# A change to a kernel

A Trainium2 kernel in raw Bass. Each change is traced through the code before it is run; then its result is given, and at the end why.

## The inputs

From the reference program:

~~~python
kernel_name = 'mk_conv_seq_d2_conv_nchw128_9ff37a'
~~~

The reference program's inputs, by name, type and shape:

~~~text
x: float32 [16, 128, 56, 56]
L0_conv_pos_w: float32 [128, 1, 3, 3]
L0_conv_pos_b: float32 [128]
L0_conv_ln1_g: float32 [128]
L0_conv_ln1_b: float32 [128]
L0_conv_qkv_w: float32 [128, 384]
L0_conv_qkv_b: float32 [384]
L0_conv_lepe_w: float32 [128, 1, 5, 5]
L0_conv_lepe_b: float32 [128]
L0_conv_wo_w: float32 [128, 128]
L0_conv_wo_b: float32 [128]
L0_conv_ln2_g: float32 [128]
L0_conv_ln2_b: float32 [128]
L0_conv_mlp_w1: float32 [128, 384]
L0_conv_mlp_b1: float32 [384]
L0_conv_mlp_w2: float32 [384, 128]
L0_conv_mlp_b2: float32 [128]
L1_conv_conv_w: float32 [128, 128, 3, 3]
L1_conv_conv_b: float32 [128]
L1_conv_gn_w: float32 [128]
L1_conv_gn_b: float32 [128]
L1_conv_in_proj_w: float32 [64, 16]
L1_conv_conv1d_w: float32 [32, 1, 4]
L1_conv_conv1d_b: float32 [32]
L1_conv_x_proj_w: float32 [33, 32]
L1_conv_dt_proj_w: float32 [32, 1]
L1_conv_dt_proj_b: float32 [32]
L1_conv_A_log: float32 [32, 16]
L1_conv_D: float32 [32]
L1_conv_out_proj_w: float32 [16, 32]
~~~

## The kernel

This version passes the check below. Parts that the changes do not touch are left out, as marked.

~~~python
from contextlib import ExitStack
import concourse.bass as bass
from concourse import mybir
FP32 = mybir.dt.float32
BF16 = mybir.dt.bfloat16
U32 = mybir.dt.uint32
ALU = mybir.AluOpType
ACT = mybir.ActivationFunctionType
AXX = mybir.AxisListType.X
IMGS, C, H, W = 16, 128, 56, 56
PIX = H * W
NWIN, WS = 7, 8
WPIX = WS * WS
P2 = NWIN * NWIN
STRIP = WS * W
HEADS, HD, TOPK = 4, 32, 4
SCALE = float(C) ** -0.5
MLP = 3
POS_TAPS, LEPE_TAPS = 9, 25
T, K, DI, NS, G = 8, 16, 32, 16, 4
# ... lines 21 to 23 left out
ONE = 1
TOK = T * C
HALF = NS // 2
NB = IMGS // G
EPS_LN, EPS_GN = 1e-6, 1e-5
_V = {}
def _columns():
    at = 0
    for name, n in (("pos_w", 9), ("pos_b", 1), ("g1", 1), ("b1", 1), ("qkv_b", 3), ("lepe_w", 25), ("lepe_b", 1),
                    ("wo_b", 1), ("g2", 1), ("b2", 1), ("mb1", 3), ("mb2", 1), ("conv_b", 1), ("gn_w", 1), ("gn_b", 1),
                    ("c1b", 1), ("dtb", 1), ("D", 1), ("alog", NS), ("headmask", 4), ("rowmask", 2)):
        _V[name] = (at, n)
        at += n
    return at
NV = _columns()
def layer0(nc, d, x3_dram, ys_dram):
    ctx = ExitStack()
    with ctx:
        def sb(name, shape, dt=FP32):
            return ctx.enter_context(nc.sbuf_tensor(name, shape, dt))
        sems = []
# ... lines 45 to 62 stand in the diff
        xpad = sb("xpad", [C, H + 2, W + 2])
        x1 = sb("x1", [C, H, W])
        qs = sb("qs", [C, P2, WPIX])
        ks = sb("ks", [C, P2 * WPIX])
# ... lines 67 to 74 stand in the diff
        lnv = sb("lnv", [C, STRIP])
        rstd = sb("rstd", [C, 2, STRIP])
        xn = sb("xn", [C, 2, NWIN, WPIX])
        xw = sb("xw", [C, P2])
        qw = sb("qw", [C, 2, P2])
        lg = sb("lg", [P2, P2])
# ... lines 81 to 103 stand in the diff
        s_cen = sem("s_cen")
        s_sq = sem("s_sq")
        s_var = sem("s_var")
# ... lines 107 to 111 left out
        s_qk = sem("s_qk")
        s_v = sem("s_v")
        s_xw = sem("s_xw")
        s_qw = sem("s_qw")
        s_qwe = sem("s_qwe")
# ... lines 117 to 124 stand in the diff
        s_ri = sem("s_ri")
# ... lines 126 to 137 stand in the diff
        s_h = sem("s_h")
        s_g = sem("s_g")
        s_y2 = sem("s_y2")
# ... lines 141 to 145 left out
        s_x3o = sem("s_x3o")
        s_yso = sem("s_yso")
        def v(name, i=0, n=1, rows=slice(None)):
# ... lines 149 to 172 stand in the diff
            sp.dma_start(wconv[:, :, :], d["conv_w"]).then_inc(s_w, 16)
            sp.wait_ge(s_zero, ONE + 1)
            def load(image):
                sp.dma_start(xpad[:, 1:H + 1, 1:W + 1],
                             d["x"][bass.ds(image, 1)].rearrange("a c h w -> c (a h) w")).then_inc(s_x, 16)
            load(0)
            with sp.Fori(0, NB) as bq:
                with sp.Fori(0, G) as bg:
                    b = bq * G + bg
                    sp.wait_ge(s_top, ONE + 3 * (b + 1))
                    sp.dma_start(ixrow[0:1, :].rearrange("a (p k) -> a p k", k=TOPK), ix8[:, 0:TOPK]
                                 ).then_inc(s_ix, 16)
# ... lines 185 to 204 stand in the diff
            sp.wait_ge(s_x3o, ONE + 16 * IMGS)
            sp.wait_ge(s_x, ONE + 16 * (IMGS + 1))
        @block.gpsimd
        def _(pool):
            for x in sems:
                pool.sem_inc(x, ONE)
            nc.gpsimd.memset(vpad[:, :, :], 0.0)
            nc.gpsimd.memset(ysb[:, :], 0.0)
# ... lines 213 to 259 stand in the diff
            act.wait_ge(s_w, ONE + 16 * N_W)
            act.wait_ge(s_fold, ONE + 1)
            for j in range(3):
                nc.scalar.activation(fb[:, j:j + 1], bank[0][:, j:j + 1], ACT.Identity, bias=v("qkv_b", j))
            for j in range(3):
# ... lines 265 to 270 stand in the diff
                nc.scalar.activation(sq[:, s % 2], bank[s % 2][:, 0:STRIP], ACT.Square).then_inc(s_sq, 1)
                act.wait_ge(s_var, ONE + n)
                nc.scalar.activation(lnv[:, :], bank[2][:, 0:STRIP], ACT.Ln, bias=epsc[:, 0:1]).then_inc(s_ln, 1)
                act.wait_ge(s_ln, ONE + n)
# ... lines 275 to 298 stand in the diff
                    act.preload_act_table_set("natural_log_exp_and_others")
                    norm(b, 0, 0)
                    for s in range(SN):
                        if s + 1 < SN:
# ... lines 303 to 309 stand in the diff
                    act.wait_ge(s_qw, ONE + 2 * b + 2)
# ... lines 311 to 334 stand in the diff
                        act.wait_ge(s_x3, ONE + b * SN + s + 1)
                        nc.scalar.activation(x3pad[:, 1 + WS * s:1 + WS * (s + 1), 1:W + 1],
                                             x1[:, WS * s:WS * (s + 1), :], ACT.Copy).then_inc(s_pad, 1)
                    for s in range(SN):
                        for j in range(MLP):
# ... lines 340 to 342 left out
                            nc.scalar.activation(hid[:, s % 2, j], bank[3 + j][:, 0:STRIP], ACT.Gelu,
                                                 bias=fb[:, 3 + j:4 + j]).then_inc(s_g, 1)
# ... lines 345 to 349 left out
                    for s in range(SN):
                        act.wait_ge(s_cv, ONE + b * SN + s + 1)
                        p = bank[s % 2]
                        at = s * STRIP
# ... lines 354 to 356 left out
                        if n < STRIP:
                            nc.scalar.activation(ysb[up, 0:WPIX], p[lo, n:STRIP], ACT.Identity,
                                                 bias=v("conv_b", rows=lo))
                        nc.scalar.activation(ysb[up, WPIX + at:WPIX + at + STRIP], p[up, 0:STRIP], ACT.Identity,
                                             bias=v("conv_b", rows=up)).then_inc(s_ys, 1)
                    act.wait_ge(s_ys, ONE + SN * (b + 1))
                    act.dma_start(ys_dram[bass.ds(bq, 1), :, :, bass.ds(bg, 1), :].rearrange("q j c g p -> c (q j g) p"),
# ... lines 364 to 366 left out
        def _(dve):
            dve.wait_ge(s_w, ONE + 16 * N_W)
            dve.wait_ge(s_fold, ONE + 1)
            nc.vector.tensor_scalar(out=wqkv[:, :], in0=wqkv[:, :], scalar1=v("g1"), scalar2=None, op0=ALU.mult)
            nc.vector.tensor_scalar(out=w1[:, :], in0=w1[:, :], scalar1=v("g2"), scalar2=None, op0=ALU.mult)
            nc.vector.tensor_scalar(out=wc1[:, :], in0=v("pos_w", 4), scalar1=1.0, scalar2=None, op0=ALU.add
                                    ).then_inc(s_prep, 1)
# ... lines 374 to 422 stand in the diff
                    dve.wait_ge(s_x, ONE + 16 * (b + 1))
                    dve.wait_ge(s_x3o, ONE + 16 * b)
                    dve.wait_ge(s_pad, ONE + SN * b)
                    nc.vector.tensor_scalar(out=x1[:, :, :], in0=xpad[:, 1:H + 1, 1:W + 1], scalar1=wc1[:, 0:1],
                                            scalar2=v("pos_b"), op0=ALU.mult, op1=ALU.add).then_inc(s_pos, 1)
                    n = 1
                    for k, (dy, dx) in enumerate(PTAPS):
                        if (dy, dx) == (0, 0):
                            continue
                        dve.wait_ge(s_pos, ONE + b * POS_TAPS + n)
                        nc.vector.scalar_tensor_tensor(
                            out=x1[:, :, :], in0=xpad[:, 1 + dy:1 + dy + H, 1 + dx:1 + dx + W],
                            scalar=v("pos_w", k), in1=x1[:, :, :], op0=ALU.mult, op1=ALU.add).then_inc(s_pos, 1)
# ... lines 436 to 438 left out
                    def normalise(s):
# ... lines 440 to 442 left out
                        nc.vector.tensor_tensor(out=xn[:, s % 2].rearrange("c w (y x) -> c w y x", y=WS),
                                                in0=by_window(bank[s % 2][:, 0:STRIP]), in1=by_window(rstd[:, s % 2]),
                                                op=ALU.mult).then_inc(s_xn, 1)
                    normalise(0)
                    for s in range(SN):
# ... lines 448 to 450 left out
                        nc.vector.tensor_reduce(out=xw[:, NWIN * s:NWIN * (s + 1)], in_=xn[:, s % 2], axis=AXX,
                                                op=ALU.add).then_inc(s_xw, 1)
                        dve.wait_ge(s_q, ONE + b * 3 * SN + 3 * s + 3)
                        nc.vector.tensor_scalar(
                            out=vpad[:, 2 + WS * s:2 + WS * (s + 1), 2:2 + W].rearrange("c y (w x) -> c w y x", x=WS),
                            in0=bank[5][:, 0:STRIP].rearrange("c (w y x) -> c w y x", w=NWIN, y=WS),
                            scalar1=fb[:, 2:3], scalar2=None, op0=ALU.add).then_inc(s_v, 1)
                        for j, (w0, w1_) in enumerate(((0, 4), (4, 7))):
                            dve.wait_ge(s_vt, ONE + b * 2 * SN + 2 * s + j + 1)
                            nc.vector.tensor_copy(vt[:, (NWIN * s + w0) * C:(NWIN * s + w1_) * C],
                                                  bank[6 + j][0:WPIX, 0:(w1_ - w0) * C]).then_inc(s_v, 1)
                    dve.wait_ge(s_lg, ONE + b + 1)
                    nc.vector.tensor_copy(lg[:, :], bank[0][0:P2, 128:128 + P2]).then_inc(s_top, 1)
                    dve.wait_ge(s_top, ONE + 3 * b + 1)
                    dve.sem_inc(s_gate, 1)
                    nc.vector.max(out=mx8[:, :], in_=lg[:, :]).then_inc(s_top, 1)
                    dve.wait_ge(s_top, ONE + 3 * b + 2)
                    dve.wait_ge(s_ix, ONE + 16 * b)
# ... lines 469 to 489 stand in the diff
                        nc.vector.scalar_tensor_tensor(out=xs, in0=bank[6 + s % 2][:, 0:STRIP], scalar=v("wo_b"),
                                                       in1=xs, op0=ALU.add, op1=ALU.add).then_inc(s_x2, 1)
                    residual(0)
                    residual(1)
                    for s in range(SN):
# ... lines 495 to 497 left out
                        nc.vector.tensor_tensor(out=xn2[:, NWIN * s:NWIN * (s + 1), :].rearrange("c w k -> c (w k)"),
                                                in0=bank[s % 2][:, 0:STRIP], in1=rstd[:, s % 2], op=ALU.mult
                                                ).then_inc(s_xn2, 1)
                    for s in range(SN):
# ... lines 502 to 504 left out
                        nc.vector.scalar_tensor_tensor(out=xs, in0=bank[6 + s % 2][:, 0:STRIP], scalar=v("mb2"),
                                                       in1=xs, op0=ALU.add, op1=ALU.add).then_inc(s_x3, 1)
        @block.tensor
        def _(pe):
            pe.wait_ge(s_w, ONE + 16 * N_W)
# ... lines 510 to 514 left out
            pe.wait_ge(s_fb, ONE + 1)
# ... lines 516 to 518 left out
            with pe.Fori(0, NB) as bq:
                with pe.Fori(0, G) as bg:
# ... lines 521 to 540 left out
                    for s in range(SN):
# ... lines 542 to 545 left out
                        for j in range(3):
                            if s == 0:
                                pe.wait_ge(s_g, ONE + b * MLP * SN)
                            elif j < 2:
                                pe.wait_ge(s_qk, ONE + b * 2 * SN + 2 * (s - 1) + j + 1)
                            else:
                                pe.wait_ge(s_v, ONE + b * 3 * SN + 3 * (s - 1) + 1)
# ... lines 553 to 556 left out
                        for j, (w0, w1_) in enumerate(((0, 4), (4, 7))):
                            if s == 0:
                                pe.wait_ge(s_x3, ONE + b * SN)
                            else:
                                pe.wait_ge(s_v, ONE + b * 3 * SN + 3 * (s - 1) + 2 + j)
                            for w in range(w0, w1_):
                                m = nc.tensor.matmul(bank[6 + j][0:WPIX, (w - w0) * C:(w - w0 + 1) * C],
# ... lines 564 to 566 left out
                    for j in range(2):
                        nc.tensor.matmul(bank[0][:, 64 * j:64 * j + P2], wqkv[:, j * C:(j + 1) * C], xw[:, :],
                                         start=True, stop=True).then_inc(s_qw, 1)
# ... lines 570 to 638 stand in the diff
                    for s in range(SN):
                        if s + 2 < SN:
# ... lines 641 to 672 left out
def sequences(nc, d, ys_dram, xr_dram):
    ctx = ExitStack()
    with ctx:
        def sb(name, shape, dt=FP32):
            return ctx.enter_context(nc.sbuf_tensor("b_" + name, shape, dt))
        sems = []
        def sem(name):
            sems.append(ctx.enter_context(nc.semaphore("b_" + name)))
            return sems[-1]
# ... lines 682 to 687 left out
        vec = sb("vec", [C, NV])
        ident = sb("ident", [C, C])
# ... lines 690 to 705 left out
        sp_ = sb("sp", [C, TOK])
# ... lines 707 to 720 left out
        s_w = sem("w")
# ... lines 722 to 744 left out
        s_use = sem("use")
# ... lines 746 to 752 left out
        s_o = sem("o")
        s_oe = sem("oe")
        s_os = sem("os")
        def v(name, i=0, n=1):
            at = _V[name][0] + i
            return vec[:, at:at + n]
        N_W = 10
# ... lines 760 to 762 left out
        DIRECT = (0, 2, 4)
        SLOTS = (("p", 0), ("p", 1), ("p", 2), ("b", 0), ("b", 1), ("b", 2), ("b", 3), ("b", 4), ("p", 3), ("b", 5),
# ... lines 765 to 800 left out
        def _(sp):
            for dst, src in ((vec, "vecs"), (ident, "ident"), (wx, "wx"), (wz, "wz"), (wdt, "xp_dt"), (dtw, "dt_w"),
                             (wbc, "xp_bc"), (wout, "w_out"), (pickf, "pick")):
                sp.dma_start(dst[:, :], d[src]).then_inc(s_w, 16)
            sp.dma_start(wtap[:, :, :], d["taps"]).then_inc(s_w, 16)
            def load(n):
                sp.dma_start(yc[:, :, :], ys_dram[bass.ds(n, 1)].rearrange("a c g p -> c (a g) p")).then_inc(s_yc, 16)
# ... lines 808 to 834 left out
        def _(pool):
            for x in reversed(sems):
                pool.sem_inc(x, ONE)
            def products(n, h):
# ... lines 839 to 841 left out
                for q, i in enumerate(POOLED):
                    pool.wait_ge(s_ce, copied(n, h, q))
                    now = hh[:, half, i, :]
# ... lines 845 to 853 left out
        def _(act):
# ... lines 855 to 867 left out
            def turned(n):
                act.wait_ge(s_t, ONE + n + 1)
                nc.scalar.activation(yT[:, :, :].rearrange("c q m -> c (q m)"), misc[0][:, :], ACT.Copy).then_inc(s_te, 1)
            def copy_c(n, h, q):
                slot = SLOTS.index(("p", q))
# ... lines 873 to 892 left out
            def part(n, h, dst, ready, done):
# ... lines 894 to 915 left out
            def decay(n, h, states):
# ... lines 917 to 920 left out
                for i in states:
                    nc.scalar.activation(dA[:, h, i, :], dt[:, C:TOK], ACT.Exp,
                                         scale=negA[:, HALF * h + i:HALF * h + i + 1]).then_inc(s_a, 1)
# ... lines 924 to 944 left out
            def body(n, par):
                first, more = is_first(n), before_end(n, 1)
# ... lines 947 to 989 left out
        def _(dve):
# ... lines 991 to 1015 left out
            def states_in(n, h, i):
                slot = SLOTS.index(("b", i))
# ... lines 1018 to 1022 left out
            def states_out(n, h, q):
                slot = SLOTS.index(("d", q))
                now = hh[:, 1 - h, DIRECT[q], :]
                dve.wait_ge(s_rep, made(n, h, slot))
                nc.vector.tensor_tensor(out=now, in0=rep[slot % 2][:, :], in1=now, op=ALU.mult).then_inc(s_use, 1)
            def recur(n, h, between):
                dve.wait_ge(s_a, ONE + NS * n + HALF * (h + 1))
                dve.wait_ge(s_use, all_b(n, h))
                for j in range(STEPS):
# ... lines 1032 to 1034 left out
                    now = hh[:, h, :, C * t:C * (t + 1)]
# ... lines 1036 to 1069 left out
        def _(pe):
# ... lines 1071 to 1073 left out
            def turn(n):
# ... lines 1075 to 1117 left out
            def repeat(n, par, h, s):
# ... lines 1119 to 1130 left out
                if prior:
                    at, was = (n, h), prior[-1]
                elif is_first(n) and h == 0:
                    at = None
                else:
                    at = (n, 0) if h == 1 else (n - 1, 1)
# ... lines 1137 to 1154 left out
            def add(n, h, i):
# ... lines 1156 to 1186 left out
            def body(n, par):
                first, more = is_first(n), before_end(n, 1)
# ... lines 1189 to 1248 left out
def normalise(nc, d, x3_dram, xr_dram, out):
    ctx = ExitStack()
    with ctx:
        def sb(name, shape, dt=FP32):
            return ctx.enter_context(nc.sbuf_tensor("c_" + name, shape, dt))
        sems = []
        def sem(name):
            sems.append(ctx.enter_context(nc.semaphore("c_" + name)))
            return sems[-1]
        red = [ctx.enter_context(nc.psum_tensor(f"c_red{i}", [C, 2], FP32)) for i in range(2)]
        S = 2
        vec = sb("vec", [C, NV])
# ... lines 1261 to 1272 left out
        s_gate = sem("gate")
        s_w = sem("w")
# ... lines 1275 to 1277 left out
        s_m = sem("m")
# ... lines 1279 to 1283 left out
        def v(name):
            return vec[:, _V[name][0]:_V[name][0] + 1]
        N_W, LOADS, STATS = 2, 6, 9
# ... lines 1287 to 1409 left out
    vecs = np.concatenate([cols[n] for n in _V], axis=1)
    w_in = a[L1 + "in_proj_w"]
    wx, wz = np.zeros((2, G, K, G, DI), f32), np.zeros((2, G, K, G, DI), f32)
    taps = np.zeros((5, 2, G, K, G, DI), f32)
# ... lines 1414 to 1436 left out
    rows = np.arange(C) % 64 // 16
# ... lines 1438 to 1457 left out
~~~

## The check

Each version is built for the chip and then run in the instruction-level simulator with its race detector on. The run must end, and the outputs must be finite and agree with the reference within bounds. A version can fail by a data race, a semaphore race, a deadlock, NaN or inf, wrong values, a read of memory that it has not written, or a refusal by the build. The simulator fills memory that was never written with NaN and refuses most reads of bytes that still belong to an earlier tile.

## Change 1, to the kernel above

~~~diff
--- before.py
+++ after.py
@@ -45,18 +45,23 @@
         def sem(name):
             sems.append(ctx.enter_context(nc.semaphore(name)))
             return sems[-1]
-        bank = [ctx.enter_context(nc.psum_tensor(f"bank{i}", [C, 512], FP32)) for i in range(8)]
+        score = ctx.enter_context(nc.psum_tensor("score", [C, HEADS, 2, TOPK * WPIX], FP32))
+        turn = ctx.enter_context(nc.psum_tensor("turn", [C, 2 * HEADS, C], FP32))
+        upper = [ctx.enter_context(nc.psum_tensor(f"upper{i}", [C, 512], FP32)) for i in range(2)]
+        bank = [score[:, i].rearrange("c u k -> c (u k)") for i in range(HEADS)]
+        bank += [turn[:, HEADS * i:HEADS * (i + 1)].rearrange("c j m -> c (j m)") for i in range(2)]
+        bank += [x[:, :] for x in upper]
         vec = sb("vec", [C, NV])
         ident = sb("ident", [C, C])
         centre = sb("centre", [C, C])
         mean = sb("mean", [C, C])
-        fold = sb("fold", [C, WPIX])
         wqkv = sb("wqkv", [C, 3 * C])
         wo = sb("wo", [C, C])
         w1 = sb("w1", [C, MLP * C])
         w2 = sb("w2", [C, MLP, C])
         wconv = sb("wconv", [C, 9, C])
         fb = sb("fb", [C, 6])
+        fbq = sb("fbq", [C, 1])
         obias = sb("obias", [C, 1])
         epsc = sb("epsc", [C, 1])
         wc1 = sb("wc1", [C, 1])
@@ -67,8 +72,7 @@
         vt = sb("vt", [WPIX, P2 * C])
         vpad = sb("vpad", [C, H + 4, W + 4])
         oacc = sb("oacc", [C, H, W])
-        att = sb("att", [C, P2, WPIX])
-        xn2 = att
+        xn2 = sb("xn2", [C, P2, WPIX])
         x3pad = sb("x3pad", [C, H + 2, W + 2])
         ysb = sb("ysb", [C, SPX])
         sq = sb("sq", [C, 2, STRIP])
@@ -81,23 +85,19 @@
         mx8 = sb("mx8", [P2, 8])
         ix8 = sb("ix8", [P2, 8], U32)
         ixrow = sb("ixrow", [1, P2 * TOPK], U32)
-        qbd = sb("qbd", [C, 2, 4, WPIX])
-        nmax = sb("nmax", [C, 2, 2])
-        prob = sb("prob", [C, 2, 2, 256])
-        psums = sb("psums", [C, 2, 2])
-        rinv = sb("rinv", [C, 2, 2])
-        rmask = sb("rmask", [C, 2, 2, 2])
-        VSLOTS = 4
-        ksel = sb("ksel", [C, 2, TOPK * WPIX])
-        vsel = sb("vsel", [2 * WPIX, VSLOTS, TOPK // 2, C])
-        pT = sb("pT", [2 * WPIX, 2, 4, C])
-        on = sb("on", [C, 2, C])
+        nmax = sb("nmax", [C, 2, HEADS])
+        prob = sb("prob", [C, 2, HEADS, TOPK * WPIX])
+        psums = sb("psums", [C, 2, HEADS])
+        rinv = sb("rinv", [C, 2, HEADS])
+        SLOTS = 3
+        ksel = sb("ksel", [C, SLOTS, 2, TOPK * WPIX])
+        vsel = sb("vsel", [2 * WPIX, SLOTS, 2, TOPK // 2, C])
+        pT = sb("pT", [2 * WPIX, 2, 2 * HEADS, C])
         hid = sb("hid", [C, 2, MLP, STRIP])
         s_gate = sem("s_gate")
         s_w = sem("s_w")
         s_prep = sem("s_prep")
         s_fb = sem("s_fb")
-        s_oz = sem("s_oz")
         s_fold = sem("s_fold")
         s_x = sem("s_x")
         s_pos = sem("s_pos")
@@ -117,8 +117,8 @@
         s_lg = sem("s_lg")
         s_top = sem("s_top")
         s_ix = sem("s_ix")
-        s_bd = sem("s_bd")
-        s_vs = [sem(f"s_vs{i}") for i in range(4)]
+        s_ks = [sem(f"s_ks{i}") for i in range(SLOTS)]
+        s_vs = [sem(f"s_vs{i}") for i in range(SLOTS)]
         s_s = sem("s_s")
         s_m = sem("s_m")
         s_p = sem("s_p")
@@ -126,12 +126,9 @@
         s_pt = sem("s_pt")
         s_pte = sem("s_pte")
         s_o = sem("s_o")
-        s_on = sem("s_on")
-        s_of = sem("s_of")
+        s_nm = sem("s_nm")
         s_oa = sem("s_oa")
         s_lepe = sem("s_lepe")
-        s_lm = sem("s_lm")
-        s_la = sem("s_la")
         s_wo = sem("s_wo")
         s_x2 = sem("s_x2")
         s_xn2 = sem("s_xn2")
@@ -149,24 +146,24 @@
             at = _V[name][0] + i
             return vec[rows, at:at + n]
         SN = NWIN
-        NW = P2
-        LQ = 3
-        LROWS = H // (LQ + 1)
-        LEPES = LEPE_TAPS * LQ
-        LEAD, BODY = 5, 8
-        TAP_MUL, TAP_ADD = (0, 1, 2, 4, 5), (2, 3, 5, 6, 7)
+        PAIRS = (P2 + 1) // 2
+        def wins(p):
+            return min(2, P2 - 2 * p)
+        def rows(p):
+            return slice(0, WPIX * wins(p))
+        def gathered(b, p):
+            same = range(p % SLOTS, PAIRS, SLOTS)
+            return ONE + 16 * TOPK * (b * sum(wins(x) for x in same) + sum(wins(x) for x in same if x <= p))
         PTAPS = [(k // 3 - 1, k % 3 - 1) for k in range(POS_TAPS)]
-        N_W = 10
-        def chosen(engine, w, windows=1):
+        N_W = 9
+        def chosen(w, windows):
             return nc.values_load_multi_w_load_instructions(
-                ixrow[0:1, bass.ds(w * TOPK, TOPK * windows)], engines=[engine], min_val=0, max_val=P2 - 1,
+                ixrow[0:1, bass.ds(w * TOPK, TOPK * windows)], engines=[mybir.EngineType.SP], min_val=0, max_val=P2 - 1,
                 skip_runtime_bounds_check_because="max_index gives places among a row's P2 scores")[1]
-        def product(dx):
-            return hid[:, dx % 2].rearrange("c j p -> c (j p)")[:, 0:LROWS * W].rearrange("c (y x) -> c y x", x=W)
         block = ctx.enter_context(nc.Block())
         @block.sync
         def _(sp):
-            for dst, src in ((vec, "vecs"), (ident, "ident"), (centre, "centre"), (mean, "mean"), (fold, "fold"),
+            for dst, src in ((vec, "vecs"), (ident, "ident"), (centre, "centre"), (mean, "mean"),
                              (wqkv, "qkv_w"), (wo, "wo_w"), (w1, "mlp_w1")):
                 sp.dma_start(dst[:, :], d[src]).then_inc(s_w, 16)
             sp.dma_start(w2[:, :, :], d["mlp_w2"].rearrange("(j p) n -> p j n", p=C)).then_inc(s_w, 16)
@@ -185,20 +182,34 @@
                     sp.wait_ge(s_pos, ONE + (b + 1) * POS_TAPS)
                     load((b + 1) % IMGS)
                     sp.wait_ge(s_ix, ONE + 16 * (b + 1))
+                    sp.wait_ge(s_qk, ONE + 2 * SN * (b + 1))
                     sp.wait_ge(s_v, ONE + 3 * SN * (b + 1))
                     sp.sem_inc(s_gate, 1)
-                    def gather(w, u, at, first=False):
-                        sp.wait_ge(s_o, ONE + b * NW if first else ONE + b * NW + w - (VSLOTS - 1))
-                        for t in range(TOPK):
-                            sp.dma_start(vsel[WPIX * (t % 2):WPIX * (t % 2 + 1), u, t // 2, :],
-                                         vt[:, bass.ds(at[t] * C, C)]).then_inc(s_vs[u], 16)
-                    at = chosen(mybir.EngineType.SP, 0, LEAD)
-                    for w in range(LEAD):
-                        gather(w, w % VSLOTS, at[w * TOPK:(w + 1) * TOPK], w < VSLOTS)
-                    with sp.Fori(0, (NW - LEAD) // VSLOTS) as k:
-                        at = chosen(mybir.EngineType.SP, k * VSLOTS + LEAD, VSLOTS)
-                        for i in range(VSLOTS):
-                            gather(k * VSLOTS + i + LEAD, (LEAD + i) % VSLOTS, at[i * TOPK:(i + 1) * TOPK])
+                    def gather(slot, at):
+                        for j in range(len(at) // TOPK):
+                            for t in range(TOPK):
+                                w = at[j * TOPK + t]
+                                sp.dma_start(ksel[:, slot, j, WPIX * t:WPIX * (t + 1)],
+                                             ks[:, bass.ds(w * WPIX, WPIX)]).then_inc(s_ks[slot], 16)
+                        for j in range(len(at) // TOPK):
+                            for t in range(TOPK):
+                                w = at[j * TOPK + t]
+                                sp.dma_start(vsel[WPIX * (t % 2):WPIX * (t % 2 + 1), slot, j, t // 2, :],
+                                             vt[:, bass.ds(w * C, C)]).then_inc(s_vs[slot], 16)
+                    per = 2 * TOPK
+                    sp.wait_ge(s_o, ONE + PAIRS * b)
+                    sp.sem_inc(s_gate, 1)
+                    at = chosen(0, 2 * SLOTS)
+                    for i in range(SLOTS):
+                        gather(i, at[per * i:per * (i + 1)])
+                    with sp.Fori(0, (PAIRS - 1) // SLOTS - 1) as k:
+                        at = chosen((k + 1) * 2 * SLOTS, 2 * SLOTS)
+                        for i in range(SLOTS):
+                            sp.wait_ge(s_o, ONE + b * PAIRS + k * SLOTS + i + 1)
+                            gather(i, at[per * i:per * (i + 1)])
+                    sp.wait_ge(s_o, ONE + b * PAIRS + PAIRS - SLOTS)
+                    sp.sem_inc(s_gate, 1)
+                    gather((PAIRS - 1) % SLOTS, chosen(P2 - 1, 1))
                     sp.wait_ge(s_x3, ONE + SN * (b + 1))
                     sp.dma_start(x3_dram[bass.ds(b, 1)].rearrange("a c p -> c (a p)"),
                                  x1[:, :, :].rearrange("c h w -> c (h w)")).then_inc(s_x3o, 16)
@@ -213,47 +224,6 @@
             nc.gpsimd.memset(epsc[:, :], EPS_LN)
             nc.gpsimd.memset(x3pad[:, :, :], 0.0)
             nc.gpsimd.memset(xpad[:, :, :], 0.0).then_inc(s_zero, 1)
-            pool.wait_ge(s_w, ONE + 16 * N_W)
-            def query_block(b, w, u, first):
-                at = chosen(mybir.EngineType.Pool, w)
-                if not first:
-                    pool.wait_ge(s_s, ONE + b * NW + w - 1)
-                nc.gpsimd.tensor_tensor(
-                    out=qbd[:, u], in0=qs[:, bass.ds(w, 1), :].broadcast_to([C, 4, WPIX]),
-                    in1=v("headmask", 0, 4).unsqueeze(2).broadcast_to([C, 4, WPIX]),
-                    op=ALU.mult).then_inc(s_bd, 1)
-                for t in range(TOPK):
-                    m = nc.gpsimd.tensor_copy(ksel[:, u, WPIX * t:WPIX * (t + 1)], ks[:, bass.ds(at[t] * WPIX, WPIX)])
-                m.then_inc(s_bd, 1)
-            with pool.Fori(0, NB) as bq:
-                with pool.Fori(0, G) as bg:
-                    b = bq * G + bg
-                    pool.wait_ge(s_lepe, ONE + LQ + b * LEPES)
-                    pool.wait_ge(s_wo, ONE + b * SN)
-                    pool.wait_ge(s_la, ONE + b * LEPE_TAPS)
-                    pool.sem_inc(s_gate, 1)
-                    nc.gpsimd.memset(oacc[:, :, :], 0.0).then_inc(s_oz, 1)
-                    pool.wait_ge(s_qk, ONE + 2 * SN * (b + 1))
-                    pool.wait_ge(s_ix, ONE + 16 * (b + 1))
-                    pool.sem_inc(s_gate, 1)
-                    def tap_add(dy, dx):
-                        tap = b * LEPE_TAPS + dy * 5 + dx
-                        pool.wait_ge(s_lm, ONE + tap + 1)
-                        pool.wait_ge(s_la, ONE + tap)
-                        dst = oacc[:, LQ * LROWS:H, :]
-                        nc.gpsimd.tensor_tensor(out=dst, in0=product(dx), in1=dst, op=ALU.add).then_inc(s_la, 1)
-                    for w in range(LEAD):
-                        query_block(b, w, w % 2, w < 2)
-                    pool.wait_ge(s_oz, ONE + b + 1)
-                    pool.sem_inc(s_gate, 1)
-                    with pool.Fori(0, 5) as dy:
-                        for i in range(BODY):
-                            query_block(b, dy * BODY + i + LEAD, (LEAD + i) % 2, False)
-                            if i in TAP_ADD:
-                                tap_add(dy, TAP_ADD.index(i))
-                    with pool.Fori(0, (NW - LEAD - 5 * BODY) // 2) as k:
-                        for i in range(2):
-                            query_block(b, k * 2 + i + LEAD + 5 * BODY, (LEAD + i) % 2, False)
         @block.scalar
         def _(act):
             act.wait_ge(s_zero, ONE + 1)
@@ -265,6 +235,8 @@
                 m = nc.scalar.activation(fb[:, 3 + j:4 + j], bank[0][:, 3 + j:4 + j], ACT.Identity, bias=v("mb1", j))
             m.then_inc(s_fb, 1)
             act.wait_ge(s_fb, ONE + 1)
+            nc.scalar.activation(fbq[:, :], fb[:, 0:1], ACT.Copy, scale=SCALE).then_inc(s_fb, 1)
+            act.wait_ge(s_fb, ONE + 2)
             def norm(b, s, second):
                 n = b * 2 * SN + s + SN * second + 1
                 act.wait_ge(s_cen, ONE + n)
@@ -275,24 +247,21 @@
                 if s >= 2:
                     act.wait_ge(s_xn2 if second else s_xn, b * SN + s - 1)
                 nc.scalar.activation(rstd[:, s % 2], lnv[:, :], ACT.Exp, scale=-0.5).then_inc(s_rs, 1)
-            def window(b, w, par, i=None):
-                n = b * NW + w
-                u = (par + 1) % 2
-                if i is None or 1 <= i <= NW:
-                    act.wait_ge(s_pt, ONE + n)
-                    if i is None or i >= 3:
-                        act.wait_ge(s_o, ONE + n - 2)
-                    nc.scalar.activation(pT[:, u].rearrange("k i m -> k (i m)"), bank[2 + u][:, :], ACT.Identity
-                                         ).then_inc(s_pte, 1)
-                if i is None or i < NW:
-                    u = par
-                    act.wait_ge(s_m, ONE + n + 1)
-                    if i is None or i >= 2:
-                        act.wait_ge(s_ri, ONE + 2 * n - 2)
-                    for hp in range(2):
-                        nc.scalar.activation(prob[:, u, hp], bank[u][:, 256 * hp:256 * hp + 256], ACT.Exp,
-                                             bias=nmax[:, u, hp:hp + 1], accum_out=psums[:, u, hp:hp + 1]
-                                             ).then_inc(s_p, 1)
+            def weights(b, p):
+                n, u = b * PAIRS + p, p % 2
+                act.wait_ge(s_m, ONE + n + 1)
+                if p >= 2:
+                    act.wait_ge(s_pt, ONE + n - 1)
+                for h in range(HEADS):
+                    nc.scalar.activation(prob[rows(p), u, h], score[rows(p), h, u], ACT.Exp,
+                                         bias=nmax[rows(p), u, h:h + 1], accum_out=psums[rows(p), u, h:h + 1]
+                                         ).then_inc(s_p, 1)
+            def turned(b, p):
+                n, u = b * PAIRS + p, p % 2
+                act.wait_ge(s_pt, ONE + n + 1)
+                if p >= 2:
+                    act.wait_ge(s_o, ONE + n - 1)
+                nc.scalar.activation(pT[:, u, :, rows(p)], turn[:, :, rows(p)], ACT.Copy).then_inc(s_pte, 1)
             with act.Fori(0, NB) as bq:
                 with act.Fori(0, G) as bg:
                     b = bq * G + bg
@@ -303,7 +272,8 @@
                             norm(b, s + 1, 0)
                         act.wait_ge(s_q, ONE + b * 3 * SN + 3 * s + 1)
                         nc.scalar.activation(qs[:, NWIN * s:NWIN * (s + 1), :].rearrange("c w k -> c (w k)"),
-                                             bank[3][:, 0:STRIP], ACT.Identity, bias=fb[:, 0:1]).then_inc(s_qk, 1)
+                                             bank[3][:, 0:STRIP], ACT.Identity, bias=fbq[:, 0:1], scale=SCALE
+                                             ).then_inc(s_qk, 1)
                         act.wait_ge(s_q, ONE + b * 3 * SN + 3 * s + 2)
                         nc.scalar.activation(ks[:, STRIP * s:STRIP * (s + 1)], bank[4][:, 0:STRIP],
                                              ACT.Identity, bias=fb[:, 1:2]).then_inc(s_qk, 1)
@@ -311,24 +281,11 @@
                     for j in range(2):
                         nc.scalar.activation(qw[:, j], bank[0][:, j * 64:j * 64 + P2], ACT.Identity,
                                              bias=fb[:, j:j + 1], scale=1.0 / WPIX).then_inc(s_qwe, 1)
-                    for w in range(LEAD):
-                        window(b, w, w % 2, w)
-                    def tap_multiply(dy, dx):
-                        tap = b * LEPE_TAPS + dy * 5 + dx
-                        act.wait_ge(s_la, ONE + tap if dx == 0 else ONE + tap - 1)
-                        act.sem_inc(s_gate, 1)
-                        nc.scalar.activation(product(dx), vpad[:, bass.ds(dy + LQ * LROWS, LROWS), dx:dx + W], ACT.Copy,
-                                             scale=vec[:, bass.ds(dy * 5 + dx + _V["lepe_w"][0], 1)]).then_inc(s_lm, 1)
-                    act.wait_ge(s_v, ONE + 3 * SN * (b + 1))
-                    with act.Fori(0, 5) as dy:
-                        for i in range(BODY):
-                            window(b, dy * BODY + i + LEAD, (LEAD + i) % 2)
-                            if i in TAP_MUL:
-                                tap_multiply(dy, TAP_MUL.index(i))
-                    with act.Fori(0, (NW - LEAD - 5 * BODY) // 2) as k:
-                        for i in range(2):
-                            window(b, k * 2 + i + LEAD + 5 * BODY, (LEAD + i) % 2)
-                    window(b, NW, NW % 2, NW)
+                    for p in range(PAIRS + 1):
+                        if p < PAIRS:
+                            weights(b, p)
+                        if p >= 1:
+                            turned(b, p - 1)
                     for s in range(SN):
                         norm(b, s, 1)
                     def pad(s):
@@ -374,49 +331,43 @@
             dve.wait_ge(s_fb, ONE + 1)
             nc.vector.tensor_tensor(out=obias[:, :], in0=fb[:, 2:3], in1=v("lepe_b"), op=ALU.add).then_inc(s_prep, 1)
             dve.wait_ge(s_prep, ONE + 2)
-            dve.sem_inc(s_lepe, LQ)
-            def lepe(b, dy, dx, part):
-                src = vpad[:, bass.ds(dy + part * LROWS, LROWS), dx:dx + W]
-                dst = oacc[:, part * LROWS:(part + 1) * LROWS, :]
-                dve.wait_ge(s_lepe, ONE + b * LEPES + (dy * 5 + dx) * LQ + part + 1)
-                nc.vector.scalar_tensor_tensor(out=dst, in0=src, scalar=vec[:, bass.ds(dy * 5 + dx + _V["lepe_w"][0], 1)],
-                                               in1=dst, op0=ALU.mult, op1=ALU.add).then_inc(s_lepe, 1)
-            def window(b, w, par, i=None, extra=()):
-                n = b * NW + w
-                if i is None or i < NW:
-                    u = par
-                    dve.wait_ge(s_s, ONE + n + 1)
-                    if i is None or i >= 2:
-                        dve.wait_ge(s_p, ONE + 2 * n - 2)
-                    nc.vector.tensor_reduce(out=nmax[:, u], in_=bank[u][:, :].rearrange("c (h k) -> c h k", h=2),
-                                            axis=AXX, op=ALU.max, negate=True).then_inc(s_m, 1)
-                for f in extra:
-                    f()
-                if i is None or 1 <= i <= NW:
-                    u = (par + 1) % 2
-                    dve.wait_ge(s_p, ONE + 2 * n)
-                    nc.vector.reciprocal(rinv[:, u], psums[:, u]).then_inc(s_ri, 1)
-                    dve.wait_ge(s_ri, ONE + 2 * n - 1)
-                    nc.vector.tensor_tensor(out=rmask[:, u], in0=rinv[:, u].unsqueeze(2).broadcast_to([C, 2, 2]),
-                                            in1=v("rowmask", 0, 2).unsqueeze(1).broadcast_to([C, 2, 2]),
-                                            op=ALU.mult).then_inc(s_ri, 1)
-                if i is None or 2 <= i <= NW + 1:
-                    u = par
-                    dve.wait_ge(s_ri, ONE + 2 * n - 2)
-                    dve.wait_ge(s_o, ONE + n - 1)
-                    if i is None or i >= 4:
-                        dve.wait_ge(s_of, ONE + n - 3)
-                    nc.vector.tensor_tensor(
-                        out=on[:, u].rearrange("c (a k) -> c a k", k=HD),
-                        in0=bank[4 + u][:, 0:C].rearrange("c (a k) -> c a k", k=HD),
-                        in1=rmask[:, u].rearrange("c a k -> c (a k)").unsqueeze(2).broadcast_to([C, 4, HD]),
-                        op=ALU.mult).then_inc(s_on, 1)
-                if i is None or 4 <= i <= NW + 3:
-                    u = par
-                    dve.wait_ge(s_of, ONE + n - 3)
-                    nc.vector.tensor_scalar(out=att[:, bass.ds(w - 4, 1), :].rearrange("c a k -> c (a k)"),
-                                            in0=bank[6 + u][:, 0:WPIX], scalar1=obias[:, 0:1], scalar2=None,
-                                            op0=ALU.add).then_inc(s_oa, 1)
+            def largest(b, p):
+                n, u = b * PAIRS + p, p % 2
+                dve.wait_ge(s_s, ONE + n + 1)
+                nc.vector.tensor_reduce(out=nmax[rows(p), u], in_=score[rows(p), :, u], axis=AXX, op=ALU.max,
+                                        negate=True).then_inc(s_m, 1)
+            def share(b, p):
+                n, u = b * PAIRS + p, p % 2
+                dve.wait_ge(s_p, ONE + HEADS * (n + 1))
+                nc.vector.reciprocal(rinv[rows(p), u], psums[rows(p), u]).then_inc(s_ri, 1)
+                dve.wait_ge(s_ri, ONE + n + 1)
+                for h in range(HEADS):
+                    now = prob[rows(p), u, h]
+                    m = nc.vector.tensor_scalar(out=now, in0=now, scalar1=rinv[rows(p), u, h:h + 1], scalar2=None,
+                                                op0=ALU.mult)
+                m.then_inc(s_nm, 1)
+            def lepe(b, k):
+                src = vpad[:, k // 5:k // 5 + H, k % 5:k % 5 + W]
+                if k == 0:
+                    dve.wait_ge(s_wo, ONE + b * SN)
+                    nc.vector.tensor_scalar(out=oacc[:, :, :], in0=src, scalar1=v("lepe_w"), scalar2=obias[:, 0:1],
+                                            op0=ALU.mult, op1=ALU.add).then_inc(s_lepe, 1)
+                else:
+                    dve.wait_ge(s_lepe, ONE + b * LEPE_TAPS + k)
+                    dve.wait_ge(s_oa, ONE + b * SN + merged(k))
+                    nc.vector.scalar_tensor_tensor(out=oacc[:, :, :], in0=src, scalar=v("lepe_w", k), in1=oacc[:, :, :],
+                                                   op0=ALU.mult, op1=ALU.add).then_inc(s_lepe, 1)
+            LAG = 3
+            def ended(r):
+                return (NWIN * r + NWIN - 1) // 2
+            def merged(k):
+                return len([r for r in range(SN) if ended(r) + LAG <= k])
+            def merge(b, r, taps):
+                dve.wait_ge(s_o, ONE + b * PAIRS + ended(r) + 1)
+                dve.wait_ge(s_lepe, ONE + b * LEPE_TAPS + taps)
+                dst = oacc[:, WS * r:WS * (r + 1), :].rearrange("c y (w x) -> c w y x", x=WS)
+                nc.vector.tensor_tensor(out=dst, in0=bank[6 + r % 2][:, 0:STRIP].rearrange(
+                    "c (w y x) -> c w y x", w=NWIN, y=WS), in1=dst, op=ALU.add).then_inc(s_oa, 1)
             with dve.Fori(0, NB) as bq:
                 with dve.Fori(0, G) as bg:
                     b = bq * G + bg
@@ -469,21 +420,16 @@
                     dve.sem_inc(s_gate, 1)
                     nc.vector.max_index(out=ix8[:, :], in_max=mx8[:, :], in_values=lg[:, :]).then_inc(s_top, 1)
                     dve.wait_ge(s_v, ONE + 3 * SN * (b + 1))
-                    dve.wait_ge(s_oz, ONE + b + 1)
-                    for w in range(LEAD):
-                        window(b, w, w % 2, w)
-                    with dve.Fori(0, 5) as dy:
-                        taps = [(lambda dx=dx, part=part: lepe(b, dy, dx, part)) for dx in range(5)
-                                for part in range(LQ)]
-                        per = len(taps) / BODY
-                        for i in range(BODY):
-                            window(b, dy * BODY + i + LEAD, (LEAD + i) % 2,
-                                   extra=taps[round(i * per):round((i + 1) * per)])
-                    with dve.Fori(0, (NW - LEAD - 5 * BODY) // 2) as k:
-                        for i in range(2):
-                            window(b, k * 2 + i + LEAD + 5 * BODY, (LEAD + i) % 2)
-                    for w in range(NW, NW + 4):
-                        window(b, w, w % 2, w)
+                    for p in range(PAIRS + LAG):
+                        if 1 <= p <= PAIRS:
+                            share(b, p - 1)
+                        if p < PAIRS:
+                            largest(b, p)
+                        for r in range(SN):
+                            if ended(r) + LAG == p:
+                                merge(b, r, min(p, LEPE_TAPS))
+                        if p < LEPE_TAPS:
+                            lepe(b, p)
                     def residual(s):
                         dve.wait_ge(s_wo, ONE + b * SN + s + 1)
                         xs = x1[:, WS * s:WS * (s + 1), :].rearrange("c y x -> c (y x)")
@@ -570,69 +516,61 @@
                     pe.wait_ge(s_qwe, ONE + 2 * b + 2)
                     nc.tensor.matmul(bank[0][0:P2, 128:128 + P2], qw[:, 0], qw[:, 1], start=True, stop=True
                                      ).then_inc(s_lg, 1)
-                    def window(w, par, slot, at, i=None):
-                        n = b * NW + w
-                        if i is None or 4 <= i <= NW + 3:
-                            u = par
-                            pe.wait_ge(s_on, ONE + n - 3)
-                            if i is None or i >= 6:
-                                pe.wait_ge(s_oa, ONE + n - 5)
-                            nc.tensor.matmul(bank[6 + u][:, 0:WPIX], on[:, u], fold[:, :], start=True, stop=True
-                                             ).then_inc(s_of, 1)
-                        if i is None or i < NW:
-                            u = par
-                            pe.wait_ge(s_bd, ONE + 2 * n + 2)
-                            if i is None or i >= 2:
-                                pe.wait_ge(s_p, ONE + 2 * n - 2)
-                            for hp in range(2):
-                                m = nc.tensor.matmul(bank[u][:, 256 * hp:256 * hp + 256],
-                                                     qbd[:, u, 2 * hp:2 * hp + 2].rearrange("c h k -> c (h k)"),
-                                                     ksel[:, u, :], start=True, stop=True)
-                            m.then_inc(s_s, 1)
-                        if i is None or 2 <= i <= NW + 1:
-                            u = par
-                            pe.wait_ge(s_pte, ONE + n - 1)
-                            pe.wait_ge(s_vs[slot], ONE + 16 * TOPK * (b * len(range(slot, NW, VSLOTS)) + at))
-                            if i is None or i >= 4:
-                                pe.wait_ge(s_on, ONE + n - 3)
-                            for hp in range(2):
-                                for c in range(2):
-                                    m = nc.tensor.matmul(bank[4 + u][:, 64 * hp:64 * hp + 64], pT[:, u, 2 * hp + c],
-                                                         vsel[:, slot, c, 64 * hp:64 * hp + 64],
+                    def scores(p):
+                        n, u, slot = b * PAIRS + p, p % 2, p % SLOTS
+                        pe.wait_ge(s_ks[slot], gathered(b, p))
+                        if p >= 2:
+                            pe.wait_ge(s_p, ONE + HEADS * (n - 1))
+                        for j in range(wins(p)):
+                            for h in range(HEADS):
+                                head = slice(HD * h, HD * (h + 1))
+                                m = nc.tensor.matmul(score[WPIX * j:WPIX * (j + 1), h, u], qs[head, 2 * p + j, :],
+                                                     ksel[head, slot, j, :], start=True, stop=True)
+                        m.then_inc(s_s, 1)
+                    def transposes(p):
+                        n, u = b * PAIRS + p, p % 2
+                        pe.wait_ge(s_nm, ONE + n + 1)
+                        if p >= 1:
+                            pe.wait_ge(s_pte, ONE + n)
+                        pe.sem_inc(s_gate, 1)
+                        for h in range(HEADS):
+                            for c in range(2):
+                                m = nc.tensor.transpose(turn[:, 2 * h + c, rows(p)], prob[rows(p), u, h, C * c:C * (c + 1)],
+                                                        ident[rows(p), rows(p)])
+                        m.then_inc(s_pt, 1)
+                    def attend(p):
+                        n, u, slot = b * PAIRS + p, p % 2, p % SLOTS
+                        pe.wait_ge(s_pte, ONE + n + 1)
+                        pe.wait_ge(s_vs[slot], gathered(b, p))
+                        for j in range(wins(p)):
+                            r, w = divmod(2 * p + j, NWIN)
+                            if w == 0 and r >= 2:
+                                pe.wait_ge(s_oa, ONE + b * SN + r - 1)
+                            for c in range(2):
+                                for h in range(HEADS):
+                                    head = slice(HD * h, HD * (h + 1))
+                                    m = nc.tensor.matmul(bank[6 + r % 2][head, WPIX * w:WPIX * (w + 1)],
+                                                         vsel[:, slot, j, c, head],
+                                                         pT[:, u, 2 * h + c, WPIX * j:WPIX * (j + 1)],
                                                          start=(c == 0), stop=(c == 1))
-                            m.then_inc(s_o, 1)
-                        if i is None or 1 <= i <= NW:
-                            u = (par + 1) % 2
-                            pe.wait_ge(s_p, ONE + 2 * n)
-                            if i is None or i >= 3:
-                                pe.wait_ge(s_pte, ONE + n - 2)
-                            for hp in range(2):
-                                for c in range(2):
-                                    m = nc.tensor.transpose(bank[2 + u][:, C * (2 * hp + c):C * (2 * hp + c + 1)],
-                                                            prob[:, u, hp, C * c:C * (c + 1)], ident[:, :])
-                            m.then_inc(s_pt, 1)
+                        m.then_inc(s_o, 1)
                     pe.wait_ge(s_qk, ONE + 2 * SN * (b + 1))
                     pe.wait_ge(s_v, ONE + 3 * SN * (b + 1))
                     pe.sem_inc(s_gate, 1)
-                    for w in range(LEAD):
-                        window(w, w % 2, (w - 2) % VSLOTS, (w - 2) // VSLOTS + 1, w)
-                    with pe.Fori(0, (NW - LEAD) // VSLOTS) as k:
-                        for i in range(VSLOTS):
-                            w = LEAD + i - 2
-                            window(k * VSLOTS + i + LEAD, (LEAD + i) % 2, w % VSLOTS, k + w // VSLOTS + 1)
-                    for w in range(NW, NW + 4):
-                        window(w, w % 2, (w - 2) % VSLOTS, (w - 2) // VSLOTS + 1, w)
+                    for p in range(PAIRS + 2):
+                        if p < PAIRS:
+                            scores(p)
+                        if 1 <= p <= PAIRS:
+                            transposes(p - 1)
+                        if p >= 2:
+                            attend(p - 2)
                     def project(s):
                         if s >= 2:
                             pe.wait_ge(s_x2, ONE + b * SN + s - 1)
                         nc.tensor.matmul(bank[6 + s % 2][:, 0:STRIP], wo[:, :], strip_of(oacc, s),
-                                         start=True, stop=False)
-                        nc.tensor.matmul(bank[6 + s % 2][:, 0:STRIP], wo[:, :],
-                                         att[:, NWIN * s:NWIN * (s + 1), :].rearrange("c w (y x) -> c y w x", y=WS),
-                                         start=False, stop=True).then_inc(s_wo, 1)
-                    pe.wait_ge(s_oa, ONE + NW * (b + 1))
-                    pe.wait_ge(s_lepe, ONE + LQ + LEPES * (b + 1))
-                    pe.wait_ge(s_la, ONE + LEPE_TAPS * (b + 1))
+                                         start=True, stop=True).then_inc(s_wo, 1)
+                    pe.wait_ge(s_oa, ONE + SN * (b + 1))
+                    pe.wait_ge(s_lepe, ONE + LEPE_TAPS * (b + 1))
                     project(0)
                     project(1)
                     cen(0, 1)
~~~

### Trace

1. Hunks in order.
 - PSUM: eight separate `bank{i}` tensors become `score` [C,4,2,256], `turn` [C,8,C] and two `upper` tensors, with `bank` as a list of views.
 - SBUF: `fold`, `qbd`, `rmask`, `on` and `att` go; `fbq` comes. `xn2` gets its own bytes. `prob`, `ksel`, `vsel` and `pT` change shape.
 - Semaphores: `s_oz`, `s_bd`, `s_on`, `s_of`, `s_lm` and `s_la` go; `s_ks[3]` and `s_nm` come, and `s_vs` drops to 3.
 - Helpers: `wins`, `rows`, `gathered`, and N_W=9.
 - SP: gathers K and V per pair of windows. Pool: its window work goes.
 - ACT: `fbq`, scaled `qs`, `weights`, `turned`. DVE: `largest`, `share`, `lepe`, `merge`.
 - PE: `scores`, `transposes`, `attend`, and `project` with one matmul.

2. Space. Removed apart from `att`/`xn2`: 256+2048+16+4096+16+16+32+2048+4096+4096+1024 = 17744 B. Added: 4+32+8192+32+32+6144+6144+8192 = 28772 B. The total for `layer0`, with `ysb` at 3200 columns (its highest printed write ends at 64+6*448+448 = 3200; SPX itself is left out), is about 207,224 B against about 212,800 B. It fits with about 5.5 KiB to spare, less small padding. PSUM: 8+4+4 KiB = 16 KiB, exactly eight banks.

3. Weights. The DMAs are seven in the list plus `w2` plus `wconv`, which is 9 = N_W. `fbq` is written after `act.wait_ge(s_fb, ONE + 1)` and read after `ONE + 2`. The waits of other engines at `ONE + 1` are still met by the earlier increment. `SCALE` is now applied in `qs`; formerly it could only enter through host data (`headmask` probably), whose lines are left out.

4. SP gathers. PAIRS=25. The prologue fills pairs 0..2. The loop makes 7 trips, k=0..6, for pairs 3..23. At k=0,i=0 the wait is `s_o` >= ONE+25b+1, so attend(0) has freed slot 0. At k=6,i=2 it is +21, for pair 23, so attend(20) is done. The tail waits for +22, so attend(21) is done and slot 24%3=0 is free. Index reads reach (7*6+6)*4 = 192, then 192:196, within 196. Slot 0 gets 17 windows per image (eight pairs of 2 and one single), as `gathered` counts. Could a later DMA fill an earlier wait? The next gather into a slot waits for `s_o` of the pair that used it, and that pair had waited on both `s_ks` and `s_vs`; so every wait is for the full issued total. The new `s_qk` wait covers the DMA reads of `ks`.

5. Operands. `scores` takes K=32 at partitions 32h and writes 64 partitions from 64j. The Trainium skill's tensor engine page allows starts at 0/32/64/96. Each row tile h keeps its own bank h, so two row tiles do not meet in one bank. `attend` has K=128, M=32 and output partitions 32h, with one column tile per head. For c=0 `start` clears only its own quadrant's bits and c=1 then adds, before the next window starts. Prob columns 128c..128c+127 are chosen windows 2c and 2c+1, and `vsel[64*(t%2), ..., t//2]` matches.

6. Turn. transposes(p) waits for `s_pte` >= ONE+n, so turned(p-1) has finished reading both banks. turned(p) waits for `s_pt`. For p=24, rows 0:64 are written and the same rows are read. `pT` reuse waits for attend(p-2). These close.

7. DVE merges. ended = 3,6,10,13,17,20,24, so merges stand at p = 6,9,13,16,20,23,27, and the loop ends at 27. At p=6 merge waits for `s_o` +4 (attend 0..3) and `s_lepe` +6 (taps 0..5), and lepe(6) waits for `s_oa` +1. At p=27 it waits for 25 taps. Bank 6 holds r=0; pair 3's window 7 goes to bank 7. r=2 starts in pair 7 after `s_oa` +1. So a merge's read and PE's writes stay in different banks. `obias` enters once, through tap 0.

8. Deadlock? scores(p) stands after attend(p-3), which needs turned(p-3), which stands after weights(p-2). largest(p) follows share(p-1), which needs weights(p-1). merge at p needs attend(p-3), issued by PE before scores(p). No cycle.

9. Softmax buffers. weights(p) waits for `s_pt` +n-1, so transposes(p-2) has read `prob`; that needed `s_nm`(p-2), so `psums` and `rinv` were read too. largest(p) overwrites `nmax` after share(p-1) saw weights(p-1) finish. Closed.

10. Score banks. `score[:, h, u]` begins at byte 2048h+1024u: both parities of a head lie in the same 2 KiB bank h. Does something keep scores(p+1) out of the bank while pair p is read? Trip p=0: PE writes `score[..., h, 0]` and increments `s_s` to ONE+1. Next come scores(1), whose only wait is `pe.wait_ge(s_ks[1], gathered(b, 1))`, since `if p >= 2` is false. In between, largest(0) has been freed by `s_s` and reads banks 0..3, partitions 0..127, at half 0; then weights(0) reads bank h on ACT. PE writes half 1 of banks 0..3 in the same quadrants. The gathers of pair 1 do not wait for either read.

11. Middle trip p=10: scores(10) waits for `s_p` >= ONE+4(n-1), that is weights(8). PE's previous waits are `s_nm`(8), in transposes(8), and attend(7). largest(9) comes after share(8) on DVE and needs only `s_s`(9). Hence scores(10) and largest(9) or weights(9) are unordered. The last case, scores(24) against pair 23, is the same. No transitive path reaches back: every wait names pair p-2 or earlier.

12. Byte ranges differ, so it is no byte race. The Trainium skill's PSUM page states that a TensorE write with a DVE or ACT access in the same bank and quadrant raises a collision even at disjoint columns, and that guarding must be by bank × quadrant. The old code kept each parity in its own bank, `bank[u]`, and so did not have this overlap.

13. Weighing. Slots, counts, fills, arithmetic and space close. The open place is the shared bank of the two parities in `score`, from scores(1) against largest(0) in the first image, and it recurs for every pair. Whether the detector counts a bank overlap at disjoint columns is the remaining doubt; the check names PSUM bank conflicts among data races. The forecast is a data race of that kind.

Verdict before the run: it fails with a data race (chance of passing: 40 in 100).

### Result

The version failed with a data race.

~~~text
PsumBankConflict: PSUM bank conflict (core 0): PE WRITE(score) and the earlier Activation READ(score) both use PSUM bank 0, partitions 0-31, and nothing orders them: the earlier instruction is Activation instruction #45 and engine PE is only synchronized with Activation instructions through #44.
Prior Instruction I-1241 : ACT Activation wait:S[s_m]>=R[Activation_tmp_1238] out=[dt.float32@prob_set:[[2048, 128], [1, 256]], dt.float32@psums_set:[[8, 128], [1, 1]]] in=[dt.float32@score_set:[[2048, 128], [1, 256]], dt.float32@nmax_set:[[8, 128], [1, 1]], 1, 0] func=ActivationFunctionType.Exp  update:S[s_p]++1
Current Instruction I-2787 :  PE Matmult wait:S[s_ks1]>=R[PE_tmp_2784] out=[dt.float32@score_set+256:[[2048, 64], [1, 256]]] in=[dt.float32@ksel_set+512:[[1536, 32], [1, 256]], dt.float32@qs_set+128:[[3136, 32], [1, 64]]] start_tensor_calc=True stop_tensor_calc=True tile_size=(32, 64) tile_position=(0, 0) 
~~~

## Trying a fix

Steps 10 to 12 found this fault: `score[:, h, 0]` and `score[:, h, 1]` share bank h. PE I-2787 (`ks1`, `score_set+256`) is scores(1) writing bank 0, and Activation #45 (I-1241) is weights(0) reading it. scores(p) has to wait for weights(p-1). Parity banks would need eight.

~~~diff
--- before.py
+++ after.py
@@ -520,6 +520,6 @@
                         n, u, slot = b * PAIRS + p, p % 2, p % SLOTS
                         pe.wait_ge(s_ks[slot], gathered(b, p))
-                        if p >= 2:
-                            pe.wait_ge(s_p, ONE + HEADS * (n - 1))
+                        if p >= 1:
+                            pe.wait_ge(s_p, ONE + HEADS * n)
                         for j in range(wins(p)):
                             for h in range(HEADS):
~~~

With `ONE + HEADS * n`, weights(p-1) has finished on all four banks, and largest(p-1) finished before it through `s_m`. The new risk is deadlock: weights(p-1) needs transposes(p-3) and turned(p-3), and the merges before largest(p-1) need at most attend(p-5), all issued earlier by PE. No cycle appears, and space is unchanged. `turn` and the output banks keep their own waits; numeric tolerance and left-out lines are the remaining doubt. Chance of passing: 86 in 100.

The patched version passed the check.

The run confirms that the added wait closes the conflict and that no second fault showed; the patched version was not run on a chip. The patch cures the fault by making PE wait for all readers of pair p-1. It gives up the overlap of `scores(p)` with the softmax reads of pair p-1, so the two halves of `score` no longer serve to overlap them.

## Why change 1 failed

The rule that decides the case is that PSUM is guarded by bank and quadrant, not by bytes. It comes from the Trainium skill's PSUM page, which measured collisions at disjoint columns, with wrong reads and status 1004, so a chip would be harmed whenever the accesses overlap in time. Before the change the same two-back wait on `s_p` sufficed, because each parity had its own `bank[u]`.

The trace in hindsight. Step 10 decided it, and step 12 supplied the rule. The result settles the doubt in step 13: the detector does count disjoint columns in one bank. Step 13 is false in "the check names PSUM bank conflicts among data races": the printed check names only a data race, and it is the message that names the bank conflict. The DVE read `largest(0)`, which step 13 puts first, is also unordered in the printed code, but the message does not name it.

Step 11 is false in "every wait names pair p-2 or earlier": `scores(p)` also waits for `gathered(b, p)`, pair p's own gather. From pair 3 on, SP orders that gather only after `s_o` of pair p-3, and the first three gathers follow the previous image's last `s_o`, so the conclusion stands. Step 3's "headmask probably" is a guess about left-out host lines. The patched version keeps the layout of `score` and changes only the wait in `scores`.

To carry over. When a change turns two alternating PSUM buffers from separate banks into halves of one bank, check that, in the quadrants both touch, each write to one half is ordered against every other engine's access to the other half, not only against the reader of the same half two steps back.
